# Hand-synchronised fp32 graph-attention layer with residual and layer norm: five engine programs software-pipelined over 64 row tiles

A Trainium2 kernel in raw Bass, reviewed for correctness before it was run.

## The reference

~~~python
import numpy as np
import jax
import jax.numpy as jnp
def _softmax(x, axis=-1):
    return jax.nn.softmax(x, axis=axis)
def _gelu(x):
    return jax.nn.gelu(x, approximate=True)
def _silu(x):
    return jax.nn.silu(x)
def _sigmoid(x):
    return jax.nn.sigmoid(x)
def _layernorm(x, axis=-1, eps=1e-5):
    m = jnp.mean(x, axis=axis, keepdims=True)
    v = jnp.var(x, axis=axis, keepdims=True)
    return (x - m) / jnp.sqrt(v + eps)
def _scatter_add(tgt, idx, src, axis=0):
    return tgt.at[idx].add(src)
def _segment_sum(src, seg, n):
    return jax.ops.segment_sum(src, seg, n)
kernel_name = 'mk_adj_resnorm_d1_adj_128_1341cc'
def setup_inputs(seed: int = 0):
    np.random.seed(seed)
    _w = jnp.asarray
    def _rec_inputs():
        import jax
        import jax.numpy as jnp
        _gk = jax.random.key(seed)
        x = -0.000929 + 1 * jax.random.normal(jax.random.fold_in(_gk, 1), (8192, 128), jnp.float32)
        _a = jax.random.bernoulli(jax.random.fold_in(_gk, 2), 0.00390625, (8192, 8192))
        _a = jnp.logical_or(_a, jnp.swapaxes(_a, -1, -2))
        _a = jnp.logical_or(_a, jnp.eye(8192, dtype=bool))
        adj = _a.astype(jnp.int32)
        return x, adj
    x, adj = _rec_inputs()
    def _L0_gnn_setup():
        import jax, jax.numpy as jnp
        import numpy as np
        N = 8192
        IN = 128
        OUT = 128
        THR = 0.0001
        ALPHA = 0.2
        NEG = -1000000000.0
        key = jax.random.key(seed)
        k1, k2, k3, k4 = jax.random.split(key, 4)
        inp = jax.random.normal(k1, (N, IN), jnp.float32)
        W = jax.random.normal(k2, (IN, OUT), jnp.float32) * (1.414 * np.sqrt(2.0 / (IN + OUT)))
        a = jax.random.normal(k3, (2 * OUT, 1), jnp.float32) * (1.414 * np.sqrt(2.0 / (2 * OUT + 1)))
        adj = jax.random.randint(k4, (N, N), 0, 2, jnp.int32)
        return {'input': inp, 'W': W, 'a': a, 'adj': adj, 'M': N}
    _L0_gnn_all = _L0_gnn_setup()
    _L0_gnn_in = {k: v for k, v in _L0_gnn_all.items() if k in ('W', 'a', )}
    del _L0_gnn_all
    return {
        "x": x,
        "adj": adj,
        "L0_gnn_W": _L0_gnn_in["W"],
        "L0_gnn_a": _L0_gnn_in["a"],
    }
def reference(x, adj, L0_gnn_W, L0_gnn_a):
    import jax
    import jax.numpy as jnp
    def _L0_gnn_ref(input, W, a, adj, M):
        import jax, jax.numpy as jnp
        import numpy as np
        N = 8192
        IN = 128
        OUT = 128
        THR = 0.0001
        ALPHA = 0.2
        NEG = -1000000000.0
        h = input @ W
        a_src = a[:OUT, 0]
        a_dst = a[OUT:, 0]
        e = jax.nn.leaky_relu((h[:M] @ a_src)[:, None] + (h @ a_dst)[None, :], negative_slope=ALPHA)
        valid = (adj[:M] > 0) & (h.sum(axis=1) != 0)[None, :]
        att = jax.nn.softmax(jnp.where(valid, e, NEG), axis=1)
        att = jnp.where(valid, att, 0.0)
        L = valid.sum(axis=1).astype(h.dtype)
        top = att.max(axis=1)
        attention = jnp.where(att >= THR, att, 0.0) * L[:, None]
        attention = jnp.where((top > THR)[:, None], attention, 0.0)
        h_prime = attention @ h
        return jax.nn.elu(h[:M] + h_prime)
    x = _layernorm(x + _L0_gnn_ref(x, L0_gnn_W, L0_gnn_a, adj, 8192), axis=-1)
    return x
_drawn_inputs = setup_inputs
def setup_inputs(seed=0):
    import zlib
    import numpy as np
    out = dict(_drawn_inputs(seed))
    spreads = {}
    factors = {}
    for name, (base, spread) in spreads.items():
        noise = np.random.default_rng([zlib.crc32(name.encode()), seed]).standard_normal(out[name].shape)
        drawn = base * np.exp(spread * noise) if base else spread * noise
        out[name] = jnp.asarray(drawn.astype(out[name].dtype))
    for name, factor in factors.items():
        out[name] = (out[name] * factor).astype(out[name].dtype)
    return out
~~~

## The kernel

A first version; none has passed the check yet.

The kernel computes the whole layer on one core in raw engine programs. A prologue forms h = xW, the per-node scores and one broadcast row of destination scores. A pipelined loop over 64 row tiles then masks, takes the softmax, thresholds, transposes and multiplies by h. Masking uses values scaled by 2^-60 against 1.0, so one vector pass both masks an edge and counts invalid entries. ELU, residual and layer norm trail the main stages by two to four tiles, on GpSimd, ScalarE and VectorE.

~~~python
import concourse.bass as bass
from concourse import mybir
from contextlib import ExitStack
def graph_attention_layer(nc, x, adj, W, a, out):
    fp32, u8, i32 = mybir.dt.float32, mybir.dt.uint8, mybir.dt.int32
    ALU = mybir.AluOpType
    ACT = mybir.ActivationFunctionType
    AX = mybir.AxisListType
    N, F = x.shape
    P = 128
    NT = N // P
    CH = 2048
    NCH = N // CH
    GB = 8
    GC = GB * P
    NG = N // GC
    GPC = CH // GC
    NTR = 2
    NPT = 4
    XB = 4
    XC = XB * P
    NX = NT // XB
    ALPHA, THR, EPS = 0.2, 1e-4, 1e-5
    BIG = float(2 ** 60)
    x_tiles = x.rearrange("(t p) f -> t p f", p=P)
    x_steps = x.rearrange("(s t p) f -> s p t f", t=XB, p=P)
    adj_tiles = adj.rearrange("(t p) n -> t p n", p=P)
    out_tiles = out.rearrange("(t p) f -> t p f", p=P)
    ctx = ExitStack()
    with ctx:
        def sb(name, shape, dt=fp32):
            return ctx.enter_context(nc.sbuf_tensor(name, shape, dt))
        def sem(name):
            return ctx.enter_context(nc.semaphore(name))
        ident = sb("ident", [P, P])
        ones = sb("ones", [P, P])
        W_sb = sb("W_sb", [P, F])
        WT_sb = sb("WT_sb", [P, P])
        a3 = sb("a3", [P, 3])
        Wa = sb("Wa", [P, 3])
        Wdst = sb("Wdst", [P, P])
        Wsum = sb("Wsum", [P, P])
        h_sb = sb("h_sb", [P, NT, F])
        s_col = sb("s_col", [P, NT, 3])
        q_row = sb("q_row", [P, N])
        adj_sb = sb("adj_sb", [P, NCH, CH], i32)
        w_sb = sb("w_sb", [P, 2, CH])
        p_sb = sb("p_sb", [P, 2, N])
        pT = sb("pT", [P, NPT, GC])
        x_in = pT[:, 0, :].rearrange("p (s t f) -> p s t f", s=2, t=XB)
        xT = pT[:, 1, :].rearrange("p (s c) -> p s c", s=2)
        n_inv = sb("n_inv", [P, 2, NCH])
        q_min = sb("q_min", [P, NX])
        K_sb = sb("K_sb", [P, 2])
        r_bias = sb("r_bias", [P, NT])
        max_c = sb("max_c", [P, 2, NCH])
        row_max = sb("row_max", [P, 2])
        shift = sb("shift", [P, 2])
        dead_row = p_sb[:, 1, :]
        sum_c = sb("sum_c", [P, 2, NCH])
        stats = sb("stats", [P, 2, 4])
        gate = sb("gate", [P, 2, 3])
        g_sb = sb("g_sb", [P, 2, F])
        neg = sb("neg", [P, 2, F])
        e_neg = sb("e_neg", [P, 2, F])
        x_res = sb("x_res", [P, 2, F])
        y_sb = sb("y_sb", [P, 2, F])
        elu = sb("elu", [P, F])
        moments = sb("moments", [P, 2, 6])
        eps = sb("eps", [P, 1])
        ln = sb("ln", [P, 2, 6])
        rs = sb("rs", [P, 2, 3])
        o_sb = sb("o_sb", [P, 2, F])
        tr_ps = [ctx.enter_context(nc.psum_tensor(f"tr_ps{i}", [P, GC], fp32)) for i in range(NTR)]
        acc_ps = [ctx.enter_context(nc.psum_tensor(f"acc_ps{i}", [P, 512], fp32)) for i in range(2)]
        h_ps = ctx.enter_context(nc.psum_tensor("h_ps", [P, 512], fp32))
        s_ps = ctx.enter_context(nc.psum_tensor("s_ps", [P, 512], fp32))
        xT_ps, d_ps = tr_ps[0][:, 0:512], tr_ps[0][:, 512:1024]
        sum_ps = tr_ps[1][:, 0:512]
        w_ps = acc_ps[0]
        passed = sem("passed")
        consts_zeroed = sem("consts_zeroed")
        consts_ready = sem("consts_ready")
        weights_loaded = sem("weights_loaded")
        WT_done = sem("WT_done")
        WT_copied = sem("WT_copied")
        Wa_done = sem("Wa_done")
        Wa_copied = sem("Wa_copied")
        W_ready = sem("W_ready")
        xin_loaded = [sem(f"xin_loaded{i}") for i in range(2)]
        xT_done = sem("xT_done")
        xT_copied = sem("xT_copied")
        first_mm = sem("first_mm")
        rows_copied = sem("rows_copied")
        h_copied = sem("h_copied")
        adj_loaded = [sem(f"adj_loaded{c}") for c in range(NCH)]
        adj_used = sem("adj_used")
        inv_ready = sem("inv_ready")
        masked_ready = sem("masked_ready")
        rowmax_ready = sem("rowmax_ready")
        qmin_done = sem("qmin_done")
        K_ready = sem("K_ready")
        q_ready = sem("q_ready")
        bias_ready = sem("bias_ready")
        shift_ready = sem("shift_ready")
        relu_done = sem("relu_done")
        exp_done = sem("exp_done")
        stats_link = sem("stats_link")
        stats_ready = sem("stats_ready")
        gate_link = sem("gate_link")
        gate_ready = sem("gate_ready")
        thr_done = sem("thr_done")
        tr_done = sem("tr_done")
        evac_done = sem("evac_done")
        mm_done = sem("mm_done")
        g_ready = sem("g_ready")
        neg_ready = sem("neg_ready")
        eneg_ready = sem("eneg_ready")
        xres_loaded = [sem(f"xres_loaded{i}") for i in range(2)]
        y_link = sem("y_link")
        y_ready = sem("y_ready")
        moments_ready = sem("moments_ready")
        var_ready = sem("var_ready")
        log_ready = sem("log_ready")
        rs_ready = sem("rs_ready")
        out_link = sem("out_link")
        out_stored = [sem(f"out_stored{i}") for i in range(2)]
        block = ctx.enter_context(nc.Block())
        def wait_apart(eng, *waits):
            for semaphore, value in waits:
                eng.wait_ge(semaphore, value)
            eng.sem_inc(passed, 1)
        def slots(eng, slot, last_lag, ahead=0):
            def straight(k):
                slot(k, k % 2, lambda lag: 0 <= k - lag < NT)
            for k in range(last_lag):
                straight(k)
            with eng.Fori(last_lag // 2, NT // 2 - ahead) as i:
                for u in range(2):
                    slot(i * 2 + u, u, lambda lag: True)
            for k in range(NT - 2 * ahead, NT + last_lag):
                straight(k)
        @block.sync
        def _(sp):
            sp.dma_start(W_sb[:, :], W).then_inc(weights_loaded, 16)
            sp.dma_start(a3[:, 0:1], a[0:F, :]).then_inc(weights_loaded, 16)
            sp.dma_start(a3[:, 1:2], a[F:2 * F, :]).then_inc(weights_loaded, 16)
            for s in range(2):
                sp.dma_start(x_in[:, s, :, :], x_steps[s]).then_inc(xin_loaded[s], 16)
            for c in range(NCH):
                sp.dma_start(adj_sb[:, c, :], adj_tiles[0, :, c * CH:(c + 1) * CH])\
                  .then_inc(adj_loaded[c], 16)
            with sp.Fori(1, NX // 2) as i:
                for u in range(2):
                    sp.wait_ge(xT_done, i * 2 + (u - 1))
                    sp.dma_start(x_in[:, u, :, :], x_steps[bass.ds(i * 2 + u, 1)].rearrange("s p t f -> p (s t) f"))\
                      .then_inc(xin_loaded[u], 16)
            with sp.Fori(1, NT) as k:
                for c in range(NCH):
                    sp.wait_ge(adj_used, k * NCH + (c + 1 - NCH))
                    sp.dma_start(adj_sb[:, c, :],
                                 adj_tiles[bass.ds(k, 1), :, c * CH:(c + 1) * CH]
                                 .rearrange("t p n -> (t p) n"))\
                      .then_inc(adj_loaded[c], 16)
        @block.gpsimd
        def _(pool):
            nc.gpsimd.memset(ident[:, :], 0.0).then_inc(consts_zeroed, 1)
            nc.gpsimd.memset(ones[:, :], 1.0).then_inc(consts_ready, 1)
            nc.gpsimd.memset(a3[:, 2:3], 1.0).then_inc(consts_ready, 1)
            nc.gpsimd.memset(eps[:, :], EPS).then_inc(consts_ready, 1)
            pool.wait_ge(consts_zeroed, 1)
            nc.gpsimd.affine_select(out=ident[:, :], in_=ident[:, :], compare_op=ALU.not_equal,
                                    fill=1.0, base=0, pattern=[[-1, P]], channel_multiplier=1)\
              .then_inc(consts_ready, 1)
            def slot(k, u, live):
                v = 1 - u
                if live(0):
                    pool.wait_ge(exp_done, (k + 1) * NCH)
                    nc.gpsimd.tensor_tensor(sum_c[:, u, 0:2], sum_c[:, u, 0:2], sum_c[:, u, 2:4],
                                            ALU.add).then_inc(stats_link, 1)
                    nc.gpsimd.tensor_tensor(n_inv[:, u, 0:2], n_inv[:, u, 0:2], n_inv[:, u, 2:4],
                                            ALU.add).then_inc(stats_link, 1)
                    pool.wait_ge(stats_link, k * 4 + 2)
                    nc.gpsimd.tensor_tensor(stats[:, u, 0:1], sum_c[:, u, 0:1], sum_c[:, u, 1:2],
                                            ALU.add).then_inc(stats_link, 1)
                    nc.gpsimd.tensor_tensor(stats[:, u, 2:3], n_inv[:, u, 0:1], n_inv[:, u, 1:2],
                                            ALU.add).then_inc(stats_link, 1)
                    wait_apart(pool, (stats_link, k * 4 + 4))
                    nc.gpsimd.tensor_scalar(stats[:, u, 3:4], stats[:, u, 2:3], -1.0, float(N),
                                            ALU.mult, ALU.add).then_inc(stats_ready, 1)
                    nc.gpsimd.tensor_scalar(stats[:, u, 1:2], stats[:, u, 0:1], THR, 0.0,
                                            ALU.mult, ALU.add).then_inc(stats_ready, 1)
                if live(2):
                    if not isinstance(k, int) or k >= 4:
                        pool.wait_ge(y_ready, k - 3)
                    pool.dma_start(x_res[:, u, :], x_tiles[bass.ds(k - 2, 1)]
                                   .rearrange("t p f -> (t p) f")).then_inc(xres_loaded[u], 16)
                    wait_apart(pool, (g_ready, k - 1))
                    nc.gpsimd.tensor_scalar(neg[:, u, :], g_sb[:, u, :], 0.0, 0.0, ALU.min, ALU.add)\
                      .then_inc(neg_ready, 1)
                if live(3):
                    j = k - 3
                    nc.gpsimd.tensor_scalar(elu[:, :], g_sb[:, v, :], 0.0, -1.0, ALU.max, ALU.add)\
                      .then_inc(y_link, 1)
                    pool.wait_ge(y_link, j * 2 + 1)
                    pool.wait_ge(eneg_ready, k - 2)
                    nc.gpsimd.tensor_tensor(elu[:, :], elu[:, :], e_neg[:, v, :], ALU.add)\
                      .then_inc(y_link, 1)
                    pool.wait_ge(y_link, j * 2 + 2)
                    if isinstance(k, int):
                        pool.wait_ge(xres_loaded[v], 16 * (j // 2 + 1))
                    else:
                        pool.wait_ge(xres_loaded[v], (j + (1 if u == 0 else 2)) * 8)
                    nc.gpsimd.tensor_tensor(y_sb[:, v, :], elu[:, :], x_res[:, v, :], ALU.add)\
                      .then_inc(y_ready, 1)
                if live(4):
                    j = k - 4
                    pool.wait_ge(rs_ready, k - 3)
                    nc.gpsimd.tensor_tensor(ln[:, u, 2:3], rs[:, u, 1:2], rs[:, u, 1:2], ALU.mult)\
                      .then_inc(out_link, 1)
                    pool.wait_ge(out_link, j * 5 + 1)
                    nc.gpsimd.tensor_tensor(ln[:, u, 3:4], ln[:, u, 2:3], rs[:, u, 2:3], ALU.mult)\
                      .then_inc(out_link, 1)
                    wait_apart(pool, (out_link, j * 5 + 2))
                    nc.gpsimd.tensor_scalar(ln[:, u, 4:5], ln[:, u, 3:4], -0.5, 1.5,
                                            ALU.mult, ALU.add).then_inc(out_link, 1)
                    pool.wait_ge(out_link, j * 5 + 3)
                    nc.gpsimd.tensor_tensor(ln[:, u, 5:6], ln[:, u, 4:5], rs[:, u, 1:2], ALU.mult)\
                      .then_inc(out_link, 1)
                    if not isinstance(k, int):
                        wait_apart(pool, (out_link, j * 5 + 4), (out_stored[u], (j - u) * 8))
                    else:
                        pool.wait_ge(out_link, j * 5 + 4)
                        if j >= 2:
                            pool.wait_ge(out_stored[u], 16 * (j // 2))
                    nc.gpsimd.tensor_scalar(o_sb[:, u, :], y_sb[:, u, :], ln[:, u, 0:1], ln[:, u, 5:6],
                                            ALU.subtract, ALU.mult).then_inc(out_link, 1)
                    pool.wait_ge(out_link, j * 5 + 5)
                    pool.dma_start(out_tiles[bass.ds(j, 1)].rearrange("t p f -> (t p) f"),
                                   o_sb[:, u, :]).then_inc(out_stored[u], 16)
            slots(pool, slot, 4)
            for u in range(2):
                pool.wait_ge(out_stored[u], 16 * (NT // 2))
        @block.scalar
        def _(act):
            act.wait_ge(consts_ready, 4)
            act.wait_ge(WT_done, 1)
            nc.scalar.copy(WT_sb[:, :], w_ps[:, 0:P]).then_inc(WT_copied, 1)
            act.wait_ge(Wa_done, 1)
            nc.scalar.copy(Wa[:, :], w_ps[:, 128:131]).then_inc(Wa_copied, 1)
            act.wait_ge(Wa_copied, 1)
            nc.scalar.mul(Wdst[:, :], ones[:, :], Wa[:, 1:2]).then_inc(W_ready, 1)
            nc.scalar.mul(Wsum[:, :], ones[:, :], Wa[:, 2:3]).then_inc(W_ready, 1)
            def first(s, u, peeled):
                act.wait_ge(xT_done, s + 1)
                if not peeled:
                    act.wait_ge(first_mm, s - 1)
                nc.scalar.copy(xT[:, u, :], xT_ps).then_inc(xT_copied, 1)
                act.wait_ge(first_mm, s + 1)
                nc.scalar.mul(q_row[:, bass.ds(s * XC, XC)], d_ps, -ALPHA / BIG).then_inc(rows_copied, 1)
            for s in range(2):
                first(s, s, True)
            with act.Fori(1, NX // 2) as i:
                for u in range(2):
                    first(i * 2 + u, u, False)
            def relu(k, u, c):
                nc.scalar.activation(p_sb[:, u, c * CH:(c + 1) * CH], q_row[:, c * CH:(c + 1) * CH],
                                     ACT.Relu, bias=r_bias[:, bass.ds(k, 1)],
                                     scale=-(1 - ALPHA) / ALPHA).then_inc(relu_done, 1)
            act.wait_ge(q_ready, NCH)
            act.wait_ge(bias_ready, 1)
            for c in range(NCH):
                relu(0, 0, c)
            def slot(k, u, live):
                v = 1 - u
                if live(0):
                    act.wait_ge(rowmax_ready, k + 1)
                    nc.scalar.mul(shift[:, u:u + 1], row_max[:, u:u + 1], -1.0).then_inc(shift_ready, 1)
                    act.wait_ge(shift_ready, k + 1)
                    for c in range(NCH):
                        pc = p_sb[:, u, c * CH:(c + 1) * CH]
                        nc.scalar.activation(pc, pc, ACT.Exp, bias=shift[:, u:u + 1],
                                             accum_out=sum_c[:, u, c:c + 1]).then_inc(exp_done, 1)
                for c in range(NCH):
                    if live(1):
                        for g in range(c * GPC, (c + 1) * GPC):
                            n = (k - 1) * NG + g
                            act.wait_ge(tr_done, n + 1)
                            if not isinstance(n, int) or n >= NPT:
                                act.wait_ge(mm_done, n + (1 - NPT))
                            nc.scalar.copy(pT[:, g % NPT, :], tr_ps[g % NTR][:, :]).then_inc(evac_done, 1)
                    if live(-1):
                        relu(k + 1, v, c)
                if live(3):
                    act.wait_ge(neg_ready, k - 2)
                    nc.scalar.activation(e_neg[:, v, :], neg[:, v, :], ACT.Exp).then_inc(eneg_ready, 1)
                if live(4):
                    act.wait_ge(var_ready, k - 3)
                    nc.scalar.activation(rs[:, u, 2:3], ln[:, u, 1:2], ACT.Identity, bias=eps[:, :])\
                      .then_inc(log_ready, 1)
                    act.wait_ge(log_ready, (k - 4) * 2 + 1)
                    nc.scalar.activation(rs[:, u, 0:1], rs[:, u, 2:3], ACT.Ln).then_inc(log_ready, 1)
                    act.wait_ge(log_ready, (k - 3) * 2)
                    nc.scalar.activation(rs[:, u, 1:2], rs[:, u, 0:1], ACT.Exp, scale=-0.5)\
                      .then_inc(rs_ready, 1)
            slots(act, slot, 4, ahead=1)
        @block.vector
        def _(dve):
            def first(s):
                dve.wait_ge(first_mm, s + 1)
                nc.vector.tensor_copy(h_sb[:, bass.ds(s * XB, XB), :],
                                      h_ps[:, :].rearrange("p (t f) -> p t f", t=XB)).then_inc(h_copied, 1)
                nc.vector.tensor_copy(s_col[:, bass.ds(s * XB, XB), :],
                                      s_ps[:, 0:3 * XB].rearrange("p (t f) -> p t f", t=XB))\
                  .then_inc(h_copied, 1)
                nc.vector.tensor_scalar(dead_row[:, bass.ds(s * XC, XC)], sum_ps, 0.0, None,
                                        ALU.is_equal).then_inc(h_copied, 1)
                dve.wait_ge(rows_copied, s + 1)
                nc.vector.tensor_reduce(q_min[:, bass.ds(s, 1)], q_row[:, bass.ds(s * XC, XC)], AX.X,
                                        ALU.min).then_inc(qmin_done, 1)
            with dve.Fori(0, NX) as s:
                first(s)
            dve.wait_ge(qmin_done, NX)
            nc.vector.tensor_reduce(K_sb[:, 1:2], q_min[:, :], AX.X, ALU.min).then_inc(K_ready, 1)
            dve.wait_ge(K_ready, 1)
            nc.vector.tensor_scalar(K_sb[:, 0:1], K_sb[:, 1:2], -1.0, None, ALU.mult).then_inc(K_ready, 1)
            dve.wait_ge(K_ready, 2)
            nc.vector.tensor_scalar(K_sb[:, 1:2], K_sb[:, 0:1], (1 - ALPHA) / ALPHA, None,
                                    ALU.mult).then_inc(K_ready, 1)
            dve.wait_ge(h_copied, NX * 3)
            for c in range(NCH):
                cols = slice(c * CH, (c + 1) * CH)
                nc.vector.scalar_tensor_tensor(out=q_row[:, cols], in0=q_row[:, cols],
                                               scalar=K_sb[:, 0:1], in1=dead_row[:, cols],
                                               op0=ALU.add, op1=ALU.max).then_inc(q_ready, 1)
            dve.wait_ge(K_ready, 3)
            nc.vector.tensor_scalar(r_bias[:, :], s_col[:, :, 0:1].rearrange("p t a -> p (t a)"),
                                    (1 - ALPHA) / BIG, K_sb[:, 1:2], ALU.mult, ALU.add)\
              .then_inc(bias_ready, 1)
            dve.wait_ge(q_ready, NCH)
            dve.wait_ge(bias_ready, 1)
            def slot(k, u, live):
                v = 1 - u
                if live(0):
                    for c in range(NCH):
                        n = k * NCH + c
                        cols = slice(c * CH, (c + 1) * CH)
                        dve.wait_ge(adj_loaded[c], (k + 1) * 16)
                        nc.vector.scalar_tensor_tensor(
                            out=w_sb[:, c % 2, :], in0=adj_sb[:, c, :], scalar=0.0,
                            in1=q_row[:, cols], op0=ALU.is_le, op1=ALU.max,
                            accum_out=n_inv[:, u, c:c + 1]).then_inc(adj_used, 1)
                        wait_apart(dve, (adj_used, n + 1), (relu_done, n + 1))
                        nc.vector.tensor_tensor_reduce(
                            out=p_sb[:, u, cols], in0=p_sb[:, u, cols], in1=w_sb[:, c % 2, :],
                            scale=BIG, scalar=-4.0 * BIG, op0=ALU.subtract, op1=ALU.max,
                            accum_out=max_c[:, u, c:c + 1]).then_inc(masked_ready, 1)
                    dve.wait_ge(masked_ready, (k + 1) * NCH)
                    nc.vector.tensor_reduce(row_max[:, u:u + 1], max_c[:, u, :], AX.X, ALU.max)\
                      .then_inc(rowmax_ready, 1)
                if live(1):
                    dve.wait_ge(stats_ready, k * 2)
                    nc.vector.reciprocal(gate[:, v, 0:1], stats[:, v, 0:1]).then_inc(gate_link, 1)
                    for c in range(NCH):
                        pc = p_sb[:, v, c * CH:(c + 1) * CH]
                        nc.vector.scalar_tensor_tensor(out=pc, in0=pc, scalar=stats[:, v, 1:2], in1=pc,
                                                       op0=ALU.is_ge, op1=ALU.mult).then_inc(thr_done, 1)
                        if c == 0:
                            dve.wait_ge(gate_link, k * 2 - 1)
                            nc.vector.scalar_tensor_tensor(
                                out=gate[:, v, 1:2], in0=gate[:, v, 0:1], scalar=THR,
                                in1=stats[:, v, 3:4], op0=ALU.is_gt, op1=ALU.mult).then_inc(gate_link, 1)
                        if c == 1:
                            dve.wait_ge(gate_link, k * 2)
                            nc.vector.tensor_tensor(gate[:, v, 2:3], gate[:, v, 1:2], gate[:, v, 0:1],
                                                    ALU.mult).then_inc(gate_ready, 1)
                if live(2):
                    dve.wait_ge(mm_done, (k - 1) * NG)
                    dve.wait_ge(gate_ready, k - 1)
                    if not isinstance(k, int) or k >= 4:
                        dve.wait_ge(y_link, (k - 3) * 2)
                    nc.vector.scalar_tensor_tensor(
                        out=g_sb[:, u, :], in0=acc_ps[u][:, 0:F], scalar=gate[:, u, 2:3],
                        in1=h_sb[:, bass.ds(k - 2, 1), :].rearrange("p a f -> p (a f)"),
                        op0=ALU.mult, op1=ALU.add).then_inc(g_ready, 1)
                if live(4):
                    dve.wait_ge(y_ready, k - 3)
                    nc.vector.bn_stats(moments[:, u, :], y_sb[:, u, :]).then_inc(moments_ready, 1)
                    wait_apart(dve, (moments_ready, k - 3))
                    nc.vector.bn_aggr(ln[:, u, 0:2], moments[:, u, :]).then_inc(var_ready, 1)
            slots(dve, slot, 4)
        @block.tensor
        def _(pe):
            pe.wait_ge(consts_ready, 4)
            pe.wait_ge(weights_loaded, 48)
            nc.tensor.transpose(w_ps[:, 0:P], W_sb[:, :], ident[:, :]).then_inc(WT_done, 1)
            pe.wait_ge(WT_copied, 1)
            nc.tensor.matmul(w_ps[:, 128:131], WT_sb[:, :], a3[:, :], start=True, stop=True)\
              .then_inc(Wa_done, 1)
            pe.wait_ge(W_ready, 2)
            def first(s, u, peeled):
                pe.wait_ge(xin_loaded[u], 16 if peeled else (s - u) * 8 + 16)
                if not peeled or s >= 1:
                    pe.wait_ge(xT_copied, s)
                for t in range(XB):
                    last = nc.tensor.transpose(xT_ps[:, t * P:(t + 1) * P], x_in[:, u, t, :], ident[:, :])
                last.then_inc(xT_done, 1)
                pe.wait_ge(xT_copied, s + 1)
                if not peeled or s >= 1:
                    pe.wait_ge(rows_copied, s)
                    pe.wait_ge(h_copied, s * 3)
                for t in range(XB):
                    xt = xT[:, u, t * P:(t + 1) * P]
                    nc.tensor.matmul(h_ps[:, t * P:(t + 1) * P], xt, W_sb[:, :], start=True, stop=True)
                    nc.tensor.matmul(s_ps[:, 3 * t:3 * t + 3], xt, Wa[:, :], start=True, stop=True)
                nc.tensor.matmul(sum_ps, Wsum[:, :], xT[:, u, :], start=True, stop=True)
                nc.tensor.matmul(d_ps, Wdst[:, :], xT[:, u, :], start=True, stop=True).then_inc(first_mm, 1)
            for s in range(2):
                first(s, s, True)
            with pe.Fori(1, NX // 2) as i:
                for u in range(2):
                    first(i * 2 + u, u, False)
            pe.wait_ge(h_copied, NX * 3)
            pe.wait_ge(rows_copied, NX)
            def tile(k, u, peeled):
                def transposes(g):
                    n = k * NG + g
                    if g % GPC == 0:
                        pe.wait_ge(thr_done, k * NCH + (g // GPC + 1))
                    if not peeled or n >= NTR:
                        pe.wait_ge(evac_done, n + (1 - NTR))
                    for b in range(GB):
                        at = g * GC + b * P
                        last = nc.tensor.transpose(tr_ps[g % NTR][:, b * P:(b + 1) * P],
                                                   p_sb[:, u, at:at + P], ident[:, :])
                    last.then_inc(tr_done, 1)
                def products(g):
                    pe.wait_ge(evac_done, k * NG + (g + 1))
                    if g == 0 and (not peeled or k >= 2):
                        pe.wait_ge(g_ready, k - 1)
                    for b in range(GB):
                        j = g * GB + b
                        last = nc.tensor.matmul(acc_ps[u][:, 0:F], pT[:, g % NPT, b * P:(b + 1) * P],
                                                h_sb[:, j, :], start=(j == 0), stop=(j == NT - 1))
                    last.then_inc(mm_done, 1)
                for g in range(NG):
                    transposes(g)
                    if g >= 1:
                        products(g - 1)
                products(NG - 1)
            for k in range(2):
                tile(k, k, True)
            with pe.Fori(1, NT // 2) as i:
                for u in range(2):
                    tile(i * 2 + u, u, False)
_INS = ["x", "adj", "L0_gnn_W", "L0_gnn_a"]
def kernel(**inputs):
    import numpy as _np
    import concourse.bacc as _bacc
    from concourse import mybir as _mybir
    from concourse.bass_utils import run_bass_kernel_spmd as _run
    nc = _bacc.Bacc("TRN2", target_bir_lowering=False, num_devices=1)
    arrays, args = {}, []
    for name in _INS:
        array = _np.ascontiguousarray(inputs[name])
        arrays[f"in_{name}"] = array
        args.append(nc.dram_tensor(f"in_{name}", array.shape, _mybir.dt.from_np(array.dtype),
                                   kind="ExternalInput").ap())
    shape = inputs["x"].shape
    out = nc.dram_tensor("out_dram", shape, _mybir.dt.float32, kind="ExternalOutput").ap()
    graph_attention_layer(nc, *args, out)
    r = _run(nc, [arrays], core_ids=[0])
    return r.results[0]["out_dram"]
~~~

## The check

The check is the build for the chip, then a run in the instruction-level simulator with its race detector on. The run must end, and the outputs must be finite and agree with the reference within bounds. The ways it can end:

A. it passes
B. a data race: two accesses to the same memory (SBUF, PSUM or DRAM) that nothing orders, a PSUM bank conflict among them
C. a semaphore race: a wait that different increments can meet, or an increment or clear that is not ordered with a wait and can change what the wait sees
D. deadlock or hang: instructions wait on each other for ever, whether the build finds the cycle, the simulator stops, or the run times out
E. NaN or inf turns up in an output or on the way
F. wrong values: finite, but they differ from the reference by more than the check allows
G. a read of memory that was never written or still holds another tile's data, or an access out of bounds
H. the build refuses the kernel: no space, an operand or instruction that the hardware rules do not allow, or a check of the builder such as low-precision accumulation
I. the chip stops the program with an error

## The review, before the run

**Space.** SBUF comes to about 207.8 KB per partition: `p_sb` 64 KiB; `h_sb`, `q_row`, `adj_sb` 32 KiB each; `w_sb`, `pT` 16 KiB each; the rest about 11 KB. The Trainium skill's SBUF page gives about 208 KiB (212,992 B) usable, so it fits with about 5 KB spare. PSUM is 2+2+1+1+1+1 = 8 banks exactly.

**Aliases.**
- `x_in` and `xT` live in `pT[0]` and `pT[1]`. ACT first overwrites them after `tr_done`, which PE raises only after all its first-phase reads.
- `dead_row` is `p_sb[:, 1, :]`. ACT's `relu(1, 1, c)` follows `act.wait_ge(q_ready, NCH)`.
- `xT_ps`, `d_ps` and `sum_ps` sit in `tr_ps`. PE waits `h_copied` 48 and `rows_copied` 16 before reuse.
- `w_ps` is `acc_ps[0]`. ACT's last read precedes `W_ready`.

**Prologue.** At step s, PE waits `xT_copied` s, `rows_copied` s and `h_copied` 3s. Sync waits `xT_done` s-1 before refilling an `x_in` half. `xin_loaded[u]` is awaited at `(s - u) * 8 + 16`, the exact total. Concurrent PE, ACT and DVE accesses fall in different banks.

**Main loop buffers.**
- `p_sb[v]`: `relu(k + 1, v, c)` follows ACT's `tr_done` waits for groups 2c and 2c+1 of tile k-1, so that chunk has been transposed.
- `tr_ps`: PE waits `evac_done` n-1. `pT`: ACT waits `mm_done` n-3. Both match two and four slots.
- `acc_ps[u]`: PE waits `g_ready` k-1, so tile k-2 has been read. Only j = 0 starts the group, and nothing else uses that bank.
- `n_inv`, `sum_c`: DVE slot k-1 waits `stats_ready` (k-1)*2 before tile k's writes. ACT's `sum_c` write follows through `rowmax_ready`.
- `g_sb`: `y_link` (k-3)*2 covers both reads of tile k-4. `neg` is covered by `eneg_ready`, and `e_neg` by `neg_ready`.
- `ln`, `rs`, `y_sb`: covered by the chain `y_ready`, `var_ready`, `rs_ready`, and GpSimd's own read of `y_sb` by its `out_link` wait.
- `x_res` and `o_sb`: `y_ready` k-3, and `out_stored[u]` at `(j - u) * 8` = 16*(j//2).
- `w_sb`: the read after write waits on `adj_used`. Reuse is by the same engine, whose `adj_used` wait in the chunk before covers the slot's last read.

**Counts.** `stats_link` gains 4 per tile, `out_link` 5, and `gate_link`, `log_ready` and `y_link` 2 each; every wait matches. For odd j, `(j + 1) * 8` equals 16*(j//2+1); for even j, `(j + 2) * 8` does. `passed` is never awaited. Each other compute semaphore has one incrementing engine. The three DMAs on `weights_loaded` are awaited at the full 48.

**Loop ends and deadlock.** ACT's `ahead=1` loop covers k = 4..61, with 62..67 straight, so relu stops at tile 63. DVE slot k needs relu(k) from ACT slot k-1, which needs thresholds from DVE slot k-1. The tails always look one slot back, or to an earlier part of the same slot. No cycle was found.

**Numerics.** q' = (α/BIG)(dmax - d) and p = (1-α)relu(s+d)/BIG. Then (p - q')·BIG is the leaky score minus a row constant. An invalid entry becomes about -2^60 and its exponential is 0. Counting 1.0 against terms near 1e-18 is exact in fp32. The top attention is 1/sum, which matches the gate. The shift by `row_max` keeps every sum at least 1. A threshold flip costs about 64·1e-4·|h|, small after the norm.

**Uninitialised reads.** All columns of `s_ps[:, 0:12]`, `moments`, `stats` and `a3` are written before use.

**Least trusted.** Three builder or semantic points that the code cannot close:
- the run-time-indexed bias `r_bias[:, bass.ds(k, 1)]`;
- merging a stride-3 axis with a unit axis in `"p t a -> p (t a)"`;
- `accum_out` on the `is_le`/`max` pass being a sum. If it reduced by max, L would be 8188 instead of about 64.

The bias is the weakest, being the only pointer scalar with a register address. The count trick clearly presumes a sum.

A 0.52, B 0.10, C 0.04, D 0.04, E 0.02, F 0.09, G 0.02, H 0.15, I 0.02

Forecast: A

## The result

The version passed the check.

## Why

The build accepted the kernel, the race detector found nothing and the outputs agreed. No earlier try or run with a part left out is shown. Every "would break" below is therefore a reading of the code and was not run.

**Scores in `p_sb`.** ACT writes `relu(k + 1, v, c)` into the half that holds tile k-1. In the same chunk step it has first passed `act.wait_ge(tr_done, n + 1)` for that chunk's two groups, so PE has already read them. Moving the relu above that group loop would let it overwrite values of tile k-1 that have not yet been transposed.

**End of the ACT loop.** `slots(act, slot, 4, ahead=1)` runs the register loop over slots 4 to 61 and slots 62 to 67 straight, where `live(-1)` is really tested. With `ahead=0` the loop would include slot 63, whose relu would read column 64 of `r_bias`. That buffer has 64 columns, so the read is out of bounds.

**Rings.** ACT waits `mm_done` at n-3 before it fills a `pT` slot, so the products of group n-4, the slot's last user, are done. A wait at n-4 would not by itself order that read before the new copy. The `tr_done` wait just above it also does so, because PE issues group n's transposes after the products of group n-2 and its matmuls complete in program order. PE's `evac_done` wait at n-1 likewise covers group n-2, the last user of its `tr_ps` tile.

**Accumulator bank.** In the main loop each `acc_ps[u]` holds one group at a time, opened only at `start=(j == 0)`, and from tile 2 on after `pe.wait_ge(g_ready, k - 1)`. The Trainium skill's PSUM page says an opening matmul clears the bits of the whole bank in the quadrants it writes, here all four, so a second open group there would spoil the first. The prologue puts many groups in `h_ps` and `s_ps`, but each is one matmul long and nothing accumulates.

**DMA semaphores.** Each adjacency chunk has its own `adj_loaded[c]`, and its next load waits for `adj_used`. Only one load per semaphore is in flight, so `(k + 1) * 16` cannot be met by another chunk. One semaphore for all four chunks could be.

**The tail's single buffer.** `elu` has one copy. From slot 4 to slot 65, `pool.wait_ge(y_ready, k - 3)` holds the new write until the previous tile's final add has read it. In slot 66 that branch is off. The previous slot ended on `pool.wait_ge(out_link, j * 5 + 5)`, for an instruction issued after that add on the same engine.

**Mask and count.** A valid entry of `w_sb` is α(dmax - d)/2^60, around 1e-18, and an invalid one is 1.0. Their fp32 sum is the exact invalid count, and `float(N)` minus it gives L. The scale is a power of two, so the multiplication by `scale=BIG` adds no rounding of its own. Left on the score scale, the same maximum would neither mask nor count.

**Normalisation.** The `Ln` and `Exp` pair gives a first inverse root. The GpSimd chain with -0.5 and 1.5 is one Newton step on it.

**Not settled.** The pass does not show the margin to the error bounds, the number of entries that flip at the threshold, or which waits are redundant. It also does not show why `wait_apart` adds an increment of `passed`, which nothing awaits. That `accum_out` sums in the mask pass is inferred from the agreeing values: a maximum would give L = 8188.

## On a chip

The Trainium skill's page on ScalarE activation LUTs gives a measured maximum of 165 ULP for exp on inputs in [1, 2) and 187 computed from the tables over [-10, 10], and an entry close to 1e-4 of its row sum could then fall on the other side of the threshold. Nothing shown covers a chip run, so timing and the actual overlap of the engines there are open.

## The review in hindsight

The forecast was right. Its checks of each ring's wait against its slot count and of the loop end hold: "ACT's `ahead=1` loop covers k = 4..61, with 62..67 straight, so relu stops at tile 63."

The three points it trusted least all held. The build accepted the register-indexed bias and the merged unit axis, and the agreeing values fit a summing `accum_out`.

Two gaps are worth naming. The review never lists `elu`, the one tail buffer without a second copy, though its protection changes form in slot 66. It is closed by `pool.wait_ge(y_ready, k - 3)` and then by the `out_link` wait of slot 65. The deadlock sentence, "The tails always look one slot back, or to an earlier part of the same slot", is also loose. GpSimd's `pool.wait_ge(eneg_ready, k - 2)` waits for ACT's matching part of the same slot. That ACT part itself waits for `neg_ready` from GpSimd's previous slot, and none of ACT's earlier waits in the slot needs GpSimd's current slot, so there is still no cycle.

## What to carry to other kernels

In a hand-synchronised pipeline, write the wait value for each ring as "last user of this slot, plus one" and check it at the first peeled trip, inside the loop and in the drained tail. Look hardest at a stage that runs ahead and at buffers with a single copy, because a guard that sits in another stage's branch can switch off in the tail. Give each DMA that can be in flight its own semaphore, or wait for the full total of all that share one.
